# A change to a kernel

A Trainium2 kernel in raw Bass. Each change is traced through the code before it is run; then its result is given, and at the end why.

## The inputs

From the reference program:

~~~python
kernel_name = 'mk_conv_attn_hybrid_d2_conv_nchw512_r2_9337fd'
~~~

The reference program's inputs, by name, type and shape:

~~~text
x: float32 [4, 256, 32, 32]
L0_conv_gn_weight: float32 [256]
L0_conv_gn_bias: float32 [256]
L0_conv_qkv_w: float32 [768, 256]
L0_conv_qkv_b: float32 [768]
L0_conv_out_w: float32 [256, 256]
L0_conv_out_b: float32 [256]
L1_attn_qW1: float32 [256, 256]
L1_attn_qW2: float32 [256, 256]
L1_attn_kW1: float32 [256, 256]
L1_attn_kW2: float32 [256, 256]
L1_attn_vW1: float32 [256, 256]
L1_attn_vW2: float32 [256, 256]
L1_attn_aWq: float32 [256, 256]
L1_attn_aWk: float32 [256, 256]
L1_attn_aWv: float32 [256, 256]
L1_attn_Wout: float32 [256, 256]
L1_ffn_gate_w: float32 [256, 8]
L1_ffn_w1: float32 [8, 256, 1024]
L1_ffn_b1: float32 [8, 1024]
L1_ffn_w2: float32 [8, 1024, 256]
L1_ffn_b2: float32 [8, 256]
L1_ffn_ln_g: float32 [256]
L1_ffn_ln_b: float32 [256]
~~~

## The kernel

This version passes the check below. Parts that the changes do not touch are left out, as marked.

~~~python
from contextlib import ExitStack
import concourse.bass as bass
from concourse import mybir
P = 128
ALU = mybir.AluOpType
ACT = mybir.ActivationFunctionType
AXX = mybir.AxisListType.X
F32 = mybir.dt.float32
F32R = mybir.dt.float32r
I32 = mybir.dt.int32
PASSES = ((0, 0), (0, 1), (1, 0))
Q1, K1, V1, AQ, AK, SQ, VO, VA, QA, KA, VB = range(11)
# ... lines 13 to 15 left out
def hybrid_block_kernel(nc, x, q_w, k_w, v_w, oT, q_b, v_b, out_b, gn, W1, W2T, a_qk, a_vT, Wout,
# ... lines 17 to 23 left out
    TILES = TOK // P
# ... lines 25 to 29 left out
    SUB = STEP // P
    STEPS = TOK * 2 // STEP + E
    COLS = STEPS * SUB
# ... lines 33 to 45 left out
    with ctx:
# ... lines 47 to 70 left out
        gn_aff = bs("gn_aff", [P, 4])
# ... lines 72 to 138 left out
        gather_at = sb("gather_at", [P, COLS + 2 * SUB], I32)
        scatter_at = sb("scatter_at", [P, COLS], I32)
        slot_w = sb("slot_w", [P, COLS])
        before = rs("before", [P, P])
# ... lines 143 to 151 left out
        top_w = rs("top_w", [P, 2, TILES])
# ... lines 153 to 168 left out
        lo_f = rs("lo_f", [P, 2, TILES])
# ... lines 170 to 172 left out
        PICK = 8
        pick_lo = rs("pick_lo", [P, 2 * TILES, P])
        pick_hi = rs("pick_hi", [P, 2 * TILES, 2, COLS])
        one_hot = rs("one_hot", [P, 2 * TILES, COLS])
        at_f = rs("at_f", [P, COLS])
        at_g = rs("at_g", [P, COLS])
        at_s = rs("at_s", [P, COLS])
        at_m = rs("at_m", [P, COLS])
# ... lines 181 to 206 left out
        S = {}
        def signal(name):
            S[name] = sem(name)
            return S[name]
# ... lines 211 to 213 left out
        wa_in = signal("wa_in")
# ... lines 215 to 224 left out
        gn_pow_out = signal("gn_pow_out")
# ... lines 226 to 231 left out
        s_mm = signal("s_mm")
        s_max = signal("s_max")
        p_exp = signal("p_exp")
        pt_mm = signal("pt_mm")
        pt_hi = signal("pt_hi")
        pt_lo = signal("pt_lo")
        av_mm = signal("av_mm")
        t_done = signal("t_done")
        ln_in = signal("ln_in")
        ln_out = signal("ln_out")
        tn_tok = signal("tn_tok")
        tn_mm = signal("tn_mm")
        tn_hi = signal("tn_hi")
        tn_lo = signal("tn_lo")
        r_mm = signal("r_mm")
        r_act = signal("r_act")
        r_dve = signal("r_dve")
        s2_mm = signal("s2_mm")
        s2_max = signal("s2_max")
        p2_exp = signal("p2_exp")
        p2_hi = signal("p2_hi")
        p2_lo = signal("p2_lo")
        v2_done = signal("v2_done")
        av2_mm = signal("av2_mm")
        added2 = signal("added2")
        tl_in = signal("tl_in")
        tl_out = signal("tl_out")
        tl_own = signal("tl_own")
        x2_done = signal("x2_done")
        xf_norm = signal("xf_norm")
        r_ready = signal("r_ready")
        xf_ready = signal("xf_ready")
        tok_out = signal("tok_out")
        xf_out = signal("xf_out")
        xf_mm = signal("xf_mm")
        xf_col = signal("xf_col")
        g_mm = signal("g_mm")
        u_read = signal("u_read")
        own = signal("own")
        pe_end = signal("pe_end")
        act_end = signal("act_end")
        dve_end = signal("dve_end")
        pool_end = signal("pool_end")
        sp_end = signal("sp_end")
        top_done = signal("top_done")
# ... lines 277 to 283 stand in the diff
        tables = signal("tables")
        own_r = signal("own_r")
        w1_in = [signal(f"w1_in{n}") for n in range(2)]
        w2_in = [signal(f"w2_in{n}") for n in range(2)]
        b_in = [signal(f"b_in{n}") for n in range(2)]
        ws_act = signal("ws_act")
        ws_dve = signal("ws_dve")
        ws_pool = signal("ws_pool")
        g_in = [signal(f"g_in{n}") for n in range(2)]
        idx_g = signal("idx_g")
        idx_s = signal("idx_s")
        xt_mm = signal("xt_mm")
        xt_hi = signal("xt_hi")
        xt_lo = signal("xt_lo")
        h_mm = signal("h_mm")
        h_act = signal("h_act")
        h_hi = signal("h_hi")
        h_lo = signal("h_lo")
        y_mm = signal("y_mm")
        y_dve = signal("y_dve")
        y_act = signal("y_act")
        added = signal("added")
        y_free = signal("y_free")
        r_in = [signal(f"r_in{n}") for n in range(G)]
        o_mm = signal("o_mm")
        o_act = signal("o_act")
        o_dve = signal("o_dve")
        o_out = signal("o_out")
        def parts(kind, operand, half):
            return [(kind, operand, half, m) for m in range(KC)]
        R = (parts("u", 0, 0) + parts("u", 1, 0) + parts("p", 0, 0) + parts("p", 1, 0)
             + parts("u", 0, 1) + parts("u", 1, 1) + parts("u", 2, 0) + parts("p", 0, 1)
             + parts("u", 2, 1) + parts("p", 1, 1))
        R += [("v", 2, j, 0) for j in range(NT // 2)]
        RG = len(R)
        R_DVE = [sum(k != "v" for k, *_ in R[:g + 1]) for g in range(RG)]
        RD = R_DVE[-1]
        R_BANKS = (4, 5, 6, 7)
        TN_AT = 5
        H1_AT = 8
        GATE_AT = 10
        GATE_MM = {13 + n: range(2 * n, 2 * n + 2) for n in range(NT // 2)}
        GATE_READ = 17
        PE_GN = {14: 0, 18: 1}
# ... lines 328 to 344 left out
        A_IN = 8 * 16
        B_IN = 14 * 16
        @block.sync
        def _(sp):
# ... lines 349 to 352 left out
            raw_in(0, q_w, wa_in)
            raw_in(1, k_w, wa_in)
            sp.dma_start(q_bias[:, :], q_b).then_inc(wa_in, 16)
            sp.dma_start(gn_aff[:, :], gn).then_inc(wa_in, 16)
            raw_in(2, v_w, wa_in)
            raw_in(3, oT, wa_in)
            sp.dma_start(vb_col[:, :], v_b).then_inc(wa_in, 16)
            with nc.allow_non_contiguous_dma(reason="rows read by every partition"):
                sp.dma_start(o_row[:, :], out_b.to_broadcast((P, C))).then_inc(wa_in, 16)
# ... lines 362 to 364 left out
            with nc.allow_non_contiguous_dma(reason="rows read by every partition"):
                sp.dma_start(g_row[:, :], ln_g.to_broadcast((P, C))).then_inc(wb_in, 16)
                sp.dma_start(b_row[:, :], ln_b.to_broadcast((P, C))).then_inc(wb_in, 16)
# ... lines 368 to 397 left out
            def expert_load(s, n, u, first):
# ... lines 399 to 428 left out
                sp.dma_start(b2t[:, n, :], b2[bass.ds(e, 1), :].to_broadcast((P, C))).then_inc(b_in[n], 16)
# ... lines 430 to 452 left out
        def _(pool):
# ... lines 454 to 482 left out
            def last_norms(b, between_norms, affines=True):
# ... lines 484 to 488 left out
                def scale(which, h):
# ... lines 490 to 492 left out
                    own_step(g.tensor_tensor(tl_mr[:, which, c], tl_mv[:, which, c, 0], tl_r[:, which, c], ALU.mult))
                    g.tensor_tensor(tl_nb[:, which, c], tl_mr[:, which, c], minus_one[:, 0:4],
                                    ALU.mult).then_inc(tl_out, 1)
# ... lines 496 to 499 left out
                def affine(h):
                    c = slice(4 * h, 4 * h + 4)
                    pool.wait_ge(xf_norm, at(b, 2, h + 1))
                    own_step(g.tensor_tensor(xf[:, c, :], xf[:, c, :],
                                             g_row[:, :].unsqueeze(1).to_broadcast((P, 4, C)), ALU.mult))
                    g.tensor_tensor(xf[:, c, :], xf[:, c, :],
                                    b_row[:, :].unsqueeze(1).to_broadcast((P, 4, C)), ALU.add).then_inc(xf_ready, 1)
                scale(0, 0)
                scale(0, 1)
# ... lines 509 to 513 left out
                scale(1, 0)
                between_norms(2)
                scale(1, 1)
# ... lines 517 to 547 left out
            for c in range(2 * TILES // PICK):
                first = c * PICK % TILES
                pool.wait_ge(one_hots, c + 1)
                g.tensor_tensor(pick_hi[:, c * PICK:(c + 1) * PICK, 0, :], one_hot[:, c * PICK:(c + 1) * PICK, :],
                                number[:, first:first + PICK].unsqueeze(2).to_broadcast((P, PICK, COLS)),
                                ALU.mult).then_inc(pick_n, 1)
# ... lines 554 to 611 left out
        def _(act):
            a = nc.scalar
            act.wait_ge(wa_in, A_IN)
# ... lines 615 to 617 left out
            def folded_hi(n):
                act.wait_ge(w_fold, FOLD_AT[n])
                if FOLDS[n] == VA:
                    a.copy(raw_vo[:, :], bank(FOLD_BANK[n])).then_inc(vo_ready, 1)
                a.copy(flat_h[:, FOLDS[n], :], bank(FOLD_BANK[n])).then_inc(w_hi, 1)
# ... lines 623 to 625 left out
            def tail_norm(b, which, h):
                src, dst, ready = ((tok, x2, x2_done), (x2, xf, xf_norm))[which]
                act.wait_ge(tl_out, at(b, 4, 2 * which + h + 1))
                for j in range(4 * h, 4 * h + 4):
                    ins = a.activation(dst[:, j, :], src[:, j, :], ACT.Identity,
                                       bias=tl_nb[:, which, j:j + 1], scale=tl_r[:, which, j:j + 1])
# ... lines 632 to 636 left out
            def image(b, first, last):
# ... lines 638 to 678 left out
                if first:
                    for n in range(2, len(FOLDS)):
                        folded_hi(n)
                for i in range(NT):
                    if first or i > 0:
                        hi1(i)
                    if not first and i in ACT_TAIL:
                        tail_norm(b - 1, *ACT_TAIL[i])
                    if i + 2 < NT:
                        exp1(i + 2)
                    if i == 6:
                        hi_tn(0)
                def exp2(i):
                    w(s2_max, NT, i + 1)
                    if i >= 2:
                        w(p2_lo, NT, i - 1)
                    a.activation(prob[:, i % 2, :], bank(2 * (i % 2), count=2), ACT.Exp,
                                 bias=neg_max[:, i:i + 1], accum_out=row_sum[:, i:i + 1]).then_inc(p2_exp, 1)
                def hi2(i):
                    w(p2_exp, NT, i + 1)
                    if i >= 2:
                        w(av2_mm, NT, i - 1)
                    a.copy(pr[0][:, i % 2, :], prob[:, i % 2, :]).then_inc(p2_hi, 1)
                n_u = 0
                for gi, (kind, o, n, m) in enumerate(R):
                    w(r_mm, RG, gi + 1)
                    src = bank(R_BANKS[gi % 4])
                    if kind == "u":
                        if n_u >= 2:
                            prior = [j for j in range(gi) if R[j][0] == "u"][-2]
                            w(r_dve, RD, R_DVE[prior])
                        a.activation(prob[:, n_u % 2, 0:HALF], src, ACT.Silu).then_inc(r_act, 1)
                        n_u += 1
                    elif kind == "p":
                        a.copy((qs, ks)[o][0][:, m, n * HALF:(n + 1) * HALF], src).then_inc(r_act, 1)
                    else:
                        a.copy(v32[:, 2 * n:2 * n + 2, :].rearrange("p j c -> p (j c)"), src).then_inc(r_act, 1)
                    if gi == RG - 3:
                        exp2(0)
                        hi2(0)
                    if gi == TN_AT - 1:
                        hi_tn(1)
                    if not first and gi in (GATE_AT, GATE_AT + 1):
                        gate_columns(b - 1, gi - GATE_AT)
                for i in range(NT):
                    if i > 0:
                        exp2(i)
# ... lines 726 to 734 stand in the diff
                image(b, False, False)
            image(B - 1, False, True)
            act.wait_ge(xf_out, (B - 1) * 16)
            for which in range(2):
                for h in range(2):
                    tail_norm(B - 1, which, h)
            for h in range(2):
                gate_columns(B - 1, h)
            act.wait_ge(xf_col, 2 * B)
            act.sem_inc(act_end, 1)
            act.wait_ge(top_done, 2)
            a.activation(exps[:, :, :], scratch[:, 0, :, :], ACT.Exp).then_inc(exp_done, 1)
            def w_piece(s, n, u, f):
                first = isinstance(s, int) and s < 2
                if f < 4:
                    if f == 0:
                        act.wait_ge(w1_in[n], at(u, 16, 16))
                        if not first:
                            act.wait_ge(h_mm, at(s, FC, -FC))
                    dst = w1s[n][0][:, :, :].rearrange("p k f -> p (k f)")
                    src = w1r
                else:
                    if f == 4:
                        act.wait_ge(w2_in[n], at(u, 16, 16))
                        if not first:
                            act.wait_ge(y_mm, at(s, FC, -FC))
                    dst = w2s[n][0][:, :, :].rearrange("p f c -> p (f c)")
                    src = w2r
                c = slice((f % 4) * 512, (f % 4 + 1) * 512)
                a.copy(dst[:, c], src[:, n, c]).then_inc(ws_act, 1)
# ... lines 765 to 772 stand in the diff
                for n in range(2):
                    s = i * 2 + n
                    act.wait_ge(b_in[n], at(i, 32, 32))
                    if first and n == 0:
                        chunks(i, n, first, True)
                    else:
                        with act.If(act.value_load(fresh[0:1, bass.ds(s + 1, 1)], min_val=0, max_val=1) == 1):
                            chunks(i, n, first, True)
                        with act.Else():
                            act.wait_ge(ws_act, at(s, 8, 8))
                            act.sem_inc(ws_act, 8)
                            chunks(i, n, first, False)
            def chunks(i, n, first, split):
                if True:
                    s = i * 2 + n
                    for f in range(FC):
                        gi = n * FC + f
                        act.wait_ge(h_mm, at(i, 2 * FC, gi + 1))
                        if not (first and gi < 4):
                            act.wait_ge(h_lo, at(i, 2 * FC, gi - 3))
                        a.activation(h32[:, gi % 4, :], bank(gi % 4, STEP), ACT.Gelu,
                                     bias=b1t[:, n, f:f + 1]).then_inc(h_act, 1)
                        if split:
                            w_piece(s + 1, 1 - n, (i if n == 0 else i + 1), f)
                        if f == 2:
                            x_hi(s + 1, 1 - n)
                        if f == 3 and not (first and n == 0):
                            y_scale(s - 1, 1 - n, first)
            def y_scale(s, n, first):
                act.wait_ge(y_dve, at(s, 1, 1))
                if not first:
                    act.wait_ge(y_free, at(s, 1, 0))
                for h in range(SUB):
                    ins = a.activation(y_w[:, n, h, :], y_b[:, h, :], ACT.Copy,
                                       scale=slot_w[:, bass.ds(s * SUB + h, 1)])
                ins.then_inc(y_act, 1)
            steps(0, True)
            with act.Fori(1, PAIRS) as i:
                with is_live(act, i):
                    steps(i, False)
            s_end = final_step(act)
            y_scale(s_end, 1, False)
            act.wait_ge(y_act, at(s_end, 1, 1))
            act.sem_inc(act_end, 1)
            for gi in range(G):
                act.wait_ge(o_mm, gi + 1)
                a.copy(cols_out[:, gi, 0, :], bank(2 * (gi % 2))).then_inc(o_act, 1)
        def route(dve, v, first_pieces):
# ... lines 821 to 828 left out
            def wide(a):
                return a.unsqueeze(2).to_broadcast((P, TILES, E))
# ... lines 831 to 835 left out
            step(v.tensor_tensor(is_top[:, :, :, :].rearrange("p k t e -> p (k t) e"),
                                 pair(top_f).unsqueeze(2).to_broadcast((P, 2 * TILES, E)),
                                 iota[:, 0:E].unsqueeze(1).to_broadcast((P, 2 * TILES, E)), ALU.is_equal))
# ... lines 839 to 842 left out
            for k in range(2):
                step(v.tensor_tensor(scratch[:, k, :, :], exps[:, :, :], is_top[:, k, :, :], ALU.mult))
            settle()
            step(v.reciprocal(zinv[:, :], zsum[:, :]))
            step(v.tensor_reduce(pair(top_w), scratch[:, :, :, :].rearrange("p k t e -> p (k t) e"), AXX, ALU.add))
            settle()
            for k in range(2):
                step(v.tensor_tensor(top_w[:, k, :], top_w[:, k, :], zinv[:, :], ALU.mult))
# ... lines 851 to 880 left out
            settle()
            step(v.tensor_scalar(base[:, :], base[:, :], float(STEP), None, ALU.mult))
            step(v.tensor_tensor(past[:, :, :], iota[:, 0:STEPS].unsqueeze(2).to_broadcast((P, STEPS, E)),
                                 ends_t[es_][:, :].unsqueeze(1).to_broadcast((P, STEPS, E)), ALU.is_ge))
            settle()
            step(v.tensor_reduce(expert_f[:, :], past[:, :, :], AXX, ALU.add))
            settle()
            step(v.tensor_scalar(live[:, :], expert_f[:, :].rearrange("p (i n) -> p i n", n=2)[:, :, 0], float(E),
                                 None, ALU.is_lt))
            step(v.tensor_scalar(end_i[:, :], ends_t[es_][:, E - 1:E], 1.0, None, ALU.add))
            step(v.tensor_tensor(other[:, 2:STEPS], expert_f[:, 2:STEPS], expert_f[:, 0:STEPS - 2], ALU.not_equal))
            step(v.memset(fresh[:, STEPS:STEPS + 2], 0))
            step(v.memset(gather_at[:, COLS:COLS + 2 * SUB], 0))
            v.tensor_scalar(expert_of[:, :], expert_f[:, :], float(E - 1), None, ALU.min).then_inc(tables, 1)
            settle()
            step(v.tensor_single_scalar(end_i[:, :], end_i[:, :], 1, ALU.logical_shift_right))
            settle()
            step(v.tensor_scalar(last_step[:, :], end_i[:, :], 2.0, -1.0, ALU.mult, ALU.add))
            settle()
            v.scalar_tensor_tensor(fresh[:, 2:STEPS], expert_f[:, 2:STEPS], float(E), other[:, 2:STEPS],
                                   ALU.is_lt, ALU.mult).then_inc(tables, 1)
            rank = bank(0, TILES * E).rearrange("p (t e) -> p t e", e=E)
            step(v.tensor_tensor(slot_all[:, :, :], rank, prefix[src][:, :, :], ALU.add))
            settle()
            step(v.tensor_tensor(slot_all[:, :, :], slot_all[:, :, :],
                                 base[:, :].unsqueeze(1).to_broadcast((P, TILES, E)), ALU.add))
            settle()
            for k in range(2):
                step(v.tensor_tensor(scratch[:, k, :, :], slot_all[:, :, :], is_top[:, k, :, :], ALU.mult))
            settle()
            step(v.tensor_reduce(pair(slot_f), scratch[:, :, :, :].rearrange("p k t e -> p (k t) e"), AXX, ALU.add))
            settle()
            step(v.tensor_copy(pair(slot_i), pair(slot_f)))
            settle()
            step(v.tensor_single_scalar(pair(lo_i), pair(slot_i), P - 1, ALU.bitwise_and))
            step(v.tensor_single_scalar(pair(hi_i), pair(slot_i), 7, ALU.logical_shift_right))
            settle()
            step(v.tensor_copy(pair(lo_f), pair(lo_i)))
            step(v.tensor_copy(pair(hi_f), pair(hi_i)))
            settle()
            for c in range(2 * TILES // PICK):
                k, t = c * PICK // TILES, slice(c * PICK % TILES, c * PICK % TILES + PICK)
                j = slice(c * PICK, (c + 1) * PICK)
                v.tensor_tensor(one_hot[:, j, :], iota[:, 0:COLS].unsqueeze(1).to_broadcast((P, PICK, COLS)),
# ... lines 925 to 935 stand in the diff
            step(v.tensor_scalar(at_f[:, :], bank(2)[:, 0:COLS], -1.0, None, ALU.add))
            settle()
            step(v.tensor_scalar(gather_at[:, 0:COLS], at_f[:, :], 0.0, None, ALU.max))
            step(v.tensor_scalar(at_m[:, :], at_f[:, :], 0.0, float(SKIP), ALU.is_lt, ALU.mult))
            settle()
            v.tensor_tensor(scatter_at[:, :], at_f[:, :], at_m[:, :], ALU.add).then_inc(tables, 1)
        @block.vector
        def _(dve):
            v = nc.vector
            count = [0]
            before_turn = [0]
            def step(ins):
                count[0] += 1
                ins.then_inc(own, 1)
            def settle():
                dve.wait_ge(own, before_turn[0] + count[0])
            def settle_aggr():
                settle()
# ... lines 954 to 960 stand in the diff
                    v.tensor_scalar(vb_wide[:, k, :], ones[:, :], vb_col[:, k:k + 1], None,
                                    ALU.mult).then_inc(vb_ready, 1)
            def folded_lo(n):
                dve.wait_ge(w_hi, HI_AT[n])
                v.tensor_tensor(flat_l[:, FOLDS[n], :], bank(FOLD_BANK[n]), flat_h[:, FOLDS[n], :].bitcast(F32),
                                ALU.subtract).then_inc(w_lo, 1)
            def group_stats(b, at_bank, part):
                def w(s, per, n):
                    dve.wait_ge(s, at(b, per, n))
                if part == 0:
                    w(x_in, 16, 16)
                    for k in range(KC):
                        for h in range(2):
                            step(v.bn_stats(gn_bn[:, k, h, :], xn[:, k, h * HALF:(h + 1) * HALF]))
                    settle_aggr()
                    for k in range(KC):
                        ins = v.bn_aggr(gn_mv[:, k, :], gn_bn[:, k, :, :].rearrange("p h s -> p (h s)"))
                    ins.then_inc(gn_stat, 1)
                elif part == 1:
                    w(gn_mm, 2, 1)
                    step(v.tensor_copy(gn_avg[:, :, :],
                                       bank(at_bank)[:, 0:2 * KC].rearrange("p (k s) -> p k s", k=KC)))
                    settle()
                    step(v.tensor_tensor(gn_d[:, :], gn_mv[:, :, 0], gn_avg[:, :, 0], ALU.subtract))
                    settle()
                    v.tensor_tensor(gn_d2[:, :], gn_d[:, :], gn_d[:, :], ALU.mult).then_inc(gn_stat, 1)
                elif part == 2:
                    w(gn_mm, 2, 2)
                    v.scalar_tensor_tensor(gn_var[:, :], bank(at_bank)[:, 8:8 + KC], GN_EPS, gn_avg[:, :, 1],
                                           ALU.add, ALU.add).then_inc(gn_pow_in, 1)
                else:
                    w(gn_pow_out, 1, 1)
                    step(v.tensor_tensor(gn_s[:, :], gn_r[:, :], gn_aff[:, 0:KC], ALU.mult))
                    settle()
                    step(v.tensor_tensor(gn_t[:, :], gn_avg[:, :, 0], gn_s[:, :], ALU.mult))
                    settle()
                    step(v.tensor_tensor(gn_t[:, :], gn_aff[:, KC:2 * KC], gn_t[:, :], ALU.subtract))
                    settle()
            def group_apply(b, k):
                v.tensor_scalar(xn[:, k, :], xn[:, k, :], gn_s[:, k:k + 1], gn_t[:, k:k + 1],
                                ALU.mult, ALU.add).then_inc(xn_done, 1)
            def group_lo(b, k):
                dve.wait_ge(xn_hi, at(b, KC, k + 1))
                v.tensor_tensor(xs[1][:, k, :], xn[:, k, :], xs[0][:, k, :].bitcast(F32),
                                ALU.subtract).then_inc(xn_lo, 1)
            def tail_add(b, h):
# ... lines 1007 to 1030 left out
            def image(b, first, last):
# ... lines 1032 to 1056 left out
                def out1(i):
# ... lines 1058 to 1062 left out
                    v.scalar_tensor_tensor(tok[:, i, :], bank(6 + i % 2)[:, 0:C], row_inv[:, i:i + 1],
                                           tok[:, i, :], ALU.mult, ALU.add).then_inc(t_done, 1)
# ... lines 1065 to 1071 left out
                def norm1(i):
                    w(ln_out, NT, i + 1)
                    v.tensor_scalar(tn[:, i, :], tok[:, i, :], ln_mv[:, i, 0:1], ln_r[:, i:i + 1],
                                    ALU.subtract, ALU.mult).then_inc(tn_tok, 1)
# ... lines 1076 to 1098 left out
                if first:
# ... lines 1100 to 1102 left out
                    for n in range(2, len(FOLDS)):
                        folded_lo(n)
# ... lines 1105 to 1124 left out
                for gi, (kind, o, n, m) in enumerate(R):
# ... lines 1126 to 1135 left out
                    elif kind == "p":
                        v.tensor_tensor((qs, ks)[o][1][:, m, c], bank(R_BANKS[gi % 4]),
                                        (qs, ks)[o][0][:, m, c].bitcast(F32), ALU.subtract).then_inc(r_dve, 1)
                    if gi == TN_AT - 1:
                        lo_tn(1)
                    if not last and gi in DVE_GN:
                        group_stats(b + 1, GN_BANK, DVE_GN[gi])
                    if not first and gi == GATE_READ:
                        gate_read(b - 1)
                settle()
                v.memset(spare[:, :], 0.0).then_inc(u_read, 1)
                def max2(i):
                    w(s2_mm, NT, i + 1)
                    v.tensor_reduce(neg_max[:, i:i + 1], bank(2 * (i % 2), count=2), AXX, ALU.max,
                                    negate=True).then_inc(s2_max, 1)
                def lo2(i):
                    w(p2_hi, NT, i + 1)
                    v.tensor_tensor(pr[1][:, i % 2, :], prob[:, i % 2, :], pr[0][:, i % 2, :].bitcast(F32),
                                    ALU.subtract).then_inc(p2_lo, 1)
                def values2(i):
                    w(p2_exp, NT, i + 1)
                    if i >= 2:
                        w(av2_mm, NT, i - 1)
                    step(v.reciprocal(row_inv[:, i:i + 1], row_sum[:, i:i + 1]))
                    settle()
                    step(v.tensor_scalar(vk[0][:, i % 2, :], v32[:, i, :], row_inv[:, i:i + 1], None, ALU.mult))
                    settle()
                    v.scalar_tensor_tensor(vk[1][:, i % 2, :], v32[:, i, :], row_inv[:, i:i + 1],
                                           vk[0][:, i % 2, :].bitcast(F32), ALU.mult,
                                           ALU.subtract).then_inc(v2_done, 1)
                max2(0)
                w(r_act, RG, RG - 3)
                values2(0)
                lo2(0)
                max2(1)
                for i in range(NT):
                    if i > 0:
                        w(r_act, RG, RG - 3 + i // 2)
                        values2(i)
                        lo2(i)
                    if i + 2 < NT:
                        max2(i + 2)
                    if not last:
                        if i in (1, 2):
# ... lines 1180 to 1195 stand in the diff
            dve.wait_ge(w_fold, 4)
            v.tensor_tensor(o_row[:, :], bank(7, C), o_row[:, :], ALU.add).then_inc(w_lo, 1)
            image(0, True, False)
            before_turn[0], count[0] = before_turn[0] + count[0], 0
            start = before_turn[0]
            with dve.Fori(1, B - 1) as b:
                before_turn[0] = at(b - 1, OWN_IMAGE, start)
                image(b, False, False)
                assert count[0] == OWN_IMAGE, count[0]
            before_turn[0], count[0] = start + (B - 2) * OWN_IMAGE, 0
            image(B - 1, False, True)
            settle()
            def tops(tiles):
                for t in tiles:
                    step(v.max(top8[:, t, :], logits[:, t, :]))
                settle()
                for t in tiles:
                    step(v.max_index(top_i[:, t, :], top8[:, t, :], logits[:, t, :]))
            tail_add(B - 1, 0)
            tail_stats(B - 1, 0, 0)
            tail_add(B - 1, 1)
            tail_stats(B - 1, 0, 1)
            tail_stats(B - 1, 1, 0)
            tops(range(0, NT))
            tail_stats(B - 1, 1, 1)
            tops(range(NT, 2 * NT))
            for h in range(2):
                c = slice(4 * h, 4 * h + 4)
                dve.wait_ge(xf_norm, 2 * (B - 1) + h + 1)
                step(v.tensor_tensor(xf[:, c, :], xf[:, c, :],
                                     g_row[:, :].unsqueeze(1).to_broadcast((P, 4, C)), ALU.mult))
                settle()
                v.tensor_tensor(xf[:, c, :], xf[:, c, :],
                                b_row[:, :].unsqueeze(1).to_broadcast((P, 4, C)), ALU.add).then_inc(xf_ready, 1)
            tops(range(2 * NT, 3 * NT))
            gate_read(B - 1)
            settle()
            tops(range(3 * NT, 4 * NT))
            settle()
            dve.sem_inc(dve_end, 1)
            ends(dve, 1, (pe_end, act_end, sp_end, pool_end))
            W_AT = (0, 1, 3, 4)
            def w_piece(s, n, u, f):
                first = isinstance(s, int) and s < 2
                if f == 0:
                    dve.wait_ge(w1_in[n], at(u, 16, 16))
                    if not first:
                        dve.wait_ge(h_mm, at(s, FC, -FC))
                dve.wait_ge(ws_act, at(s, 8, f + 1))
                c = slice(f * 512, (f + 1) * 512)
                v.tensor_tensor(w1s[n][1][:, :, :].rearrange("p k f -> p (k f)")[:, c], w1r[:, n, c],
                                w1s[n][0][:, :, :].rearrange("p k f -> p (k f)")[:, c].bitcast(F32),
                                ALU.subtract).then_inc(ws_dve, 1)
            def first_pieces():
                for f in range(4):
                    w_piece(0, 0, 0, f)
# ... lines 1252 to 1257 left out
            def y_bias(s, n, first):
# ... lines 1259 to 1261 left out
                ins = v.tensor_tensor(y_b[:, :, :], bank(4 + n).rearrange("p (h c) -> p h c", h=SUB),
                                      b2t[:, n:n + 1, :].to_broadcast((P, SUB, C)), ALU.add)
# ... lines 1264 to 1277 left out
            def chunks(i, n, first, split):
                if True:
                    s = i * 2 + n
                    for f in range(FC):
# ... lines 1282 to 1291 left out
                        if split and f in W_AT:
                            w_piece(s + 1, 1 - n, (i if n == 0 else i + 1), W_AT.index(f))
# ... lines 1294 to 1307 left out
        def _(pe):
# ... lines 1309 to 1323 left out
            def group_average(b, at_bank, part):
                pe.wait_ge(gn_stat, at(b, 2, part + 1))
                if part == 0:
                    t.matmul(bank(at_bank)[:, 0:2 * KC], same_group[:, :],
                             gn_mv[:, :, :].rearrange("p k s -> p (k s)"),
                             start=True, stop=True).then_inc(gn_mm, 1)
                else:
                    t.matmul(bank(at_bank)[:, 8:8 + KC], same_group[:, :], gn_d2[:, :],
                             start=True, stop=True).then_inc(gn_mm, 1)
# ... lines 1333 to 1363 left out
            def image(b, first, last):
# ... lines 1365 to 1440 left out
                for gi, (kind, o, n, m) in enumerate(R):
# ... lines 1442 to 1447 left out
                    if not last and gi in PE_GN:
                        if not first:
                            pe.wait_ge(xf_col, at(b - 1, 2, 2))
                        group_average(b + 1, GN_BANK, PE_GN[gi])
# ... lines 1452 to 1469 left out
                    out = bank(R_BANKS[gi % 4])
                    if kind == "u":
                        for k in range(KC):
                            ins = three(out, weight(Q1 + o, k, m),
                                        [a[:, k, n * HALF:(n + 1) * HALF] for a in xs], k == 0, k == KC - 1)
                    elif kind == "p":
                        for k in range(KC):
                            three(out, weight(AQ + o, k, m),
                                  [a[:, k, n * HALF:(n + 1) * HALF] for a in xs], k == 0, False)
                        for k in range(KC):
                            ins = three(out, weight(QA + o, k, m),
                                        [a[:, k, n * HALF:(n + 1) * HALF] for a in us[o % 2]], False, k == KC - 1)
                    else:
                        for h in range(2):
                            j = 2 * n + h
                            for k in range(KC):
                                three(out[:, h * C:(h + 1) * C], [a[:, k, j * P:(j + 1) * P] for a in xs],
                                      weight_row(VA, k), k == 0, False)
                            for k in range(KC):
                                ins = three(out[:, h * C:(h + 1) * C], [a[:, k, j * P:(j + 1) * P] for a in us[0]],
                                            weight_row(VB, k), False, k == KC - 1)
                    ins.then_inc(r_mm, 1)
                def mix2(i):
                    w(p2_lo, NT, i + 1)
                    w(v2_done, NT, i + 1)
                    if i == 0:
                        w(r_act, RG, RG)
                        w(r_dve, RD, RD)
                    for j in range(NT):
                        ins = three(bank(4 + j // 2)[:, j % 2 * C:(j % 2 + 1) * C],
                                    [a[:, i % 2, j * P:(j + 1) * P] for a in pr],
                                    [a[:, i % 2, :] for a in vk], i == 0 and j % 2 == 0, i == NT - 1,
                                    skip_group_check=True)
                    ins.then_inc(av2_mm, 1)
                scores(1, ks, qs, s2_mm)
                for i in range(NT):
                    if i + 2 < NT:
                        w(p2_exp, NT, i + 1)
                        scores(i + 2, ks, qs, s2_mm)
                    if i >= NT - 2 and not last:
                        if i == NT - 2:
                            w(p2_exp, NT, NT - 1)
                            pe.wait_ge(xn_lo, at(b + 1, KC, KC))
                        project(b + 1, i - (NT - 2))
# ... lines 1514 to 1522 stand in the diff
                for k in range(KC):
                    ins = t.matmul(bank(6)[:, m:m + 1], raw[:, 1, k * C + m * P:k * C + (m + 1) * P],
                                   q_bias[:, k:k + 1], start=(k == 0), stop=(k == KC - 1))
            ins.then_inc(w_fold, 1)
            pe.wait_ge(vb_ready, KC)
            for k in range(KC):
                ins = t.matmul(bank(7, C), vb_wide[:, k, :], raw[:, 3, k * C:(k + 1) * C],
                               start=(k == 0), stop=(k == KC - 1))
            ins.then_inc(w_fold, 1)
            pe.wait_ge(w_lo, 1)
            image(0, True, False)
            with pe.Fori(1, B - 1) as b:
                image(b, False, False)
            image(B - 1, False, True)
            pe.wait_ge(p2_exp, B * NT)
            gate_turn(B - 1)
            gate(B - 1, range(NT))
            pe.wait_ge(g_mm, B)
            pe.sem_inc(pe_end, 1)
            pe.wait_ge(top_done, 3)
            pe.wait_ge(num_done, 3)
            flat = either[:, :, :].rearrange("p t e -> p (t e)")
            t.matmul(bank(0, TILES * E), before[:, :], flat, start=True, stop=True)
# ... lines 1546 to 1553 stand in the diff
            pe.wait_ge(tables, 4)
            def x_turn(s, n, u):
                pe.wait_ge(g_in[n], at(u, SUB * 16, SUB * 16))
                if not (isinstance(s, int) and s == 0):
                    pe.wait_ge(xt_lo, at(s, 1, 0))
                for k in range(KC):
                    for h in range(SUB):
                        ins = t.transpose(bank(6)[:, k * STEP + h * P:k * STEP + (h + 1) * P],
                                          xg[:, n, h, k * P:(k + 1) * P], ident[:, :])
                ins.then_inc(xt_mm, 1)
            def first_product(i, s, n, f, new):
                gi = n * FC + f
                if f == 0:
                    pe.wait_ge(xt_lo, at(s, 1, 1))
                    pe.wait_ge(ws_dve, at(s, 4, 4))
                if not (new and gi < 4):
                    pe.wait_ge(h_act, at(i, 2 * FC, gi - 3))
                for k in range(KC):
                    ins = three(bank(gi % 4, STEP), [a[:, k, f * P:(f + 1) * P] for a in w1s[n % 2]],
                                [a[:, k, :] for a in xt[n % 2]], k == 0, k == KC - 1)
                ins.then_inc(h_mm, 1)
            def second_product(i, s, n, f, new):
                gi = n * FC + f
                pe.wait_ge(h_lo, at(i, 2 * FC, gi + 1))
                if f % 2 == 0:
                    pe.wait_ge(ws_act, at(s, 8, 5 + f // 2))
                    pe.wait_ge(ws_pool, at(s, 4, 1 + f // 2))
                if f == 0:
                    if not new:
                        pe.wait_ge(y_dve, at(s, 1, -1))
                for h in range(SUB):
                    ins = three(bank(4 + n)[:, h * C:(h + 1) * C], [a[:, f, h * P:(h + 1) * P] for a in hs],
                                [a[:, f, :] for a in w2s[n]], f == 0 and h == 0, f == FC - 1,
                                skip_group_check=True)
                ins.then_inc(y_mm, 1)
            AHEAD = 3
            x_turn(0, 0, 0)
            for f in range(AHEAD):
                first_product(0, 0, 0, f, True)
            def steps(i, first):
                for gi in range(2 * FC):
                    n, f = gi // FC, gi % FC
                    s = i * 2 + n
                    if f == 1:
                        x_turn(s + 1, 1 - n, (i if n == 0 else i + 1))
# ... lines 1599 to 1658 left out
~~~

## The check

Each version is built for the chip and then run in the instruction-level simulator with its race detector on. The run must end, and the outputs must be finite and agree with the reference within bounds. A version can fail by a data race, a semaphore race, a deadlock, NaN or inf, wrong values, a read of memory that it has not written, or a refusal by the build. The simulator fills memory that was never written with NaN and refuses most reads of bytes that still belong to an earlier tile.

## Change 1, to the kernel above

~~~diff
--- before.py
+++ after.py
@@ -277,7 +277,9 @@
         exp_done = signal("exp_done")
         rank_mm = signal("rank_mm")
         one_hots = signal("one_hots")
+        pick_rows = signal("pick_rows")
         pick_w = signal("pick_w")
+        pick_w_act = signal("pick_w_act")
         pick_n = signal("pick_n")
         pick_mm = signal("pick_mm")
         num_done = signal("num_done")
@@ -726,9 +728,9 @@
                         hi2(i)
                     if not last and i in (2, 3):
                         norm_hi(b + 1, i - 2)
-            folded_hi(0)
             for k in range(KC):
                 norm_hi(0, k)
+            folded_hi(0)
             folded_hi(1)
             image(0, True, False)
             with act.Fori(1, B - 1) as b:
@@ -765,8 +767,14 @@
             def x_hi(s, n):
                 act.wait_ge(xt_mm, at(s, 1, 1))
                 a.copy(xt[n][0][:, :, :].rearrange("p k t -> p (k t)"), bank(6)).then_inc(xt_hi, 1)
-            for f in range(8):
-                w_piece(0, 0, 0, f)
+            for c in range(1, 2 * TILES // PICK, 2):
+                act.wait_ge(one_hots, c + 1)
+                for j in range(c * PICK, (c + 1) * PICK):
+                    ins = a.activation(pick_hi[:, j, 1, :], one_hot[:, j, :], ACT.Copy,
+                                       scale=top_w[:, j // TILES, j % TILES:j % TILES + 1])
+                ins.then_inc(pick_w_act, 1)
+                w_piece(0, 0, 0, c - 1)
+                w_piece(0, 0, 0, c)
             act.wait_ge(tables, 4)
             x_hi(0, 0)
             def steps(i, first):
@@ -925,11 +933,13 @@
                                 hi_f[:, k, t].unsqueeze(2).to_broadcast((P, PICK, COLS)),
                                 ALU.is_equal).then_inc(one_hots, 1)
                 v.tensor_tensor(pick_lo[:, j, :], iota[:, :].unsqueeze(1).to_broadcast((P, PICK, P)),
-                                lo_f[:, k, t].unsqueeze(2).to_broadcast((P, PICK, P)), ALU.is_equal)
-                dve.wait_ge(one_hots, c + 1)
-                v.tensor_tensor(pick_hi[:, j, 1, :], one_hot[:, j, :],
-                                top_w[:, k, t].unsqueeze(2).to_broadcast((P, PICK, COLS)),
-                                ALU.mult).then_inc(pick_w, 1)
+                                lo_f[:, k, t].unsqueeze(2).to_broadcast((P, PICK, P)),
+                                ALU.is_equal).then_inc(pick_rows, 1)
+                if c % 2 == 0:
+                    dve.wait_ge(one_hots, c + 1)
+                    v.tensor_tensor(pick_hi[:, j, 1, :], one_hot[:, j, :],
+                                    top_w[:, k, t].unsqueeze(2).to_broadcast((P, PICK, COLS)),
+                                    ALU.mult).then_inc(pick_w, 1)
             first_pieces()
             dve.wait_ge(pick_mm, 2 * TILES)
             v.tensor_copy(slot_w[:, :], bank(2)[:, COLS:2 * COLS]).then_inc(tables, 1)
@@ -954,7 +964,7 @@
                 v.memset(spare[:, :], 0.0)
             flat_h = wh[:, :, :, :].rearrange("p w k c -> p w (k c)")
             flat_l = wl[:, :, :, :].rearrange("p w k c -> p w (k c)")
-            def first_block_weights():
+            def bias_columns():
                 dve.wait_ge(c_made, CONSTANTS)
                 dve.wait_ge(wa_in, A_IN)
                 for k in range(KC):
@@ -1180,16 +1190,14 @@
                             group_apply(b + 1, i - 1)
                         if i in (3, 4):
                             group_lo(b + 1, i - 3)
-            group_stats(0, 3, 0)
-            first_block_weights()
-            group_stats(0, 3, 1)
-            group_stats(0, 3, 2)
-            group_stats(0, 3, 3)
+            for part in range(4):
+                group_stats(0, 3, part)
             for k in range(KC):
                 group_apply(0, k)
-            folded_lo(0)
+            bias_columns()
             for k in range(KC):
                 group_lo(0, k)
+            folded_lo(0)
             dve.wait_ge(w_fold, 3)
             v.tensor_copy(s_bias[:, :], bank(6)[:, 0:KC]).then_inc(w_lo, 1)
             folded_lo(1)
@@ -1514,9 +1522,9 @@
                     mix2(i)
             pe.wait_ge(c_made, CONSTANTS)
             group_average(0, 3, 0)
+            group_average(0, 3, 1)
             pe.wait_ge(w_hi, 1)
             fold(4, raw[:, 0, :], raw[:, 1, :])
-            group_average(0, 3, 1)
             fold(5, raw[:, 2, :], raw[:, 3, :])
             pe.wait_ge(w_hi, 2)
             for m in range(KC):
@@ -1546,8 +1554,10 @@
             t.matmul(bank(1, TILES * E), ones[:, :], flat, start=True, stop=True).then_inc(rank_mm, 1)
             for j in range(2 * TILES):
                 if j % PICK == 0:
-                    pe.wait_ge(pick_w, j // PICK + 1)
-                    pe.wait_ge(pick_n, j // PICK + 1)
+                    c = j // PICK
+                    pe.wait_ge(pick_rows, c + 1)
+                    pe.wait_ge(pick_n, c + 1)
+                    pe.wait_ge((pick_w, pick_w_act)[c % 2], c // 2 + 1)
                 t.matmul(bank(2, 2 * COLS), pick_lo[:, j, :],
                          pick_hi[:, j, :, :].rearrange("p a c -> p (a c)"),
                          start=(j == 0), stop=(j == 2 * TILES - 1)).then_inc(pick_mm, 1)
~~~

### Trace

1. Hunks in order.
 - Signals: `pick_rows` and `pick_w_act` are added.
 - ACT start: `folded_hi(0)` moves behind `norm_hi(0, k)`.
 - ACT routing: the eight `w_piece(0, 0, 0, f)` calls are interleaved with activations that write `pick_hi[:, j, 1, :]` for odd chunks.
 - DVE `route`: `pick_lo` now increments `pick_rows`, and the weight product runs only for even c.
 - DVE: `first_block_weights` becomes `bias_columns`.
 - DVE start: the four `group_stats` parts run together, the call with the `c_made` and `wa_in` waits moves behind `group_apply`, and `folded_lo(0)` moves behind `group_lo`.
 - PE start: `group_average(0, 3, 1)` moves ahead of `pe.wait_ge(w_hi, 1)`.
 - PE pick loop: three waits per chunk, on `pick_rows`, `pick_n` and one of `(pick_w, pick_w_act)`.

2. New semaphore counts. `tops(range(3 * NT, 4 * NT))` covers the last tiles, so TILES = 4·NT. ACT's `neg_max`/`prob` loops and `xf` in two halves of four tiles give NT = 8, so TILES = 32, 2·TILES = 64 and there are 8 chunks of PICK = 8. DVE increments `pick_w` at c = 0, 2, 4, 6, reaching 4. ACT's `range(1, 8, 2)` increments `pick_w_act` at c = 1, 3, 5, 7, reaching 4. PE at c = 0 waits `pick_w` ≥ 1, at c = 1 `pick_w_act` ≥ 1, at c = 4 `pick_w` ≥ 3, and at c = 7 `pick_w_act` ≥ 4. Each count is met by exactly the chunk it needs. Each new semaphore has one incrementing engine.

3. Does every w piece still run, in order? c = 1 gives pieces 0 and 1, c = 3 gives 2 and 3, c = 5 gives 4 and 5, and c = 7 gives 6 and 7. The f == 0 wait on `w1_in` and the f == 4 wait on `w2_in` are both still reached. `ws_act` reaches 8 as before.

4. Can ACT read `one_hot` or `top_w` too early? ACT waits `one_hots` ≥ c + 1, which the DVE write of chunk c raises on completion. `top_w` is last written by `step(v.tensor_tensor(top_w[:, k, :], ...))`, and several `settle()` calls stand between that and the first `one_hots`. Those waits on `own_r` mean `top_w` had landed before `one_hots` could rise. For c = 5, j = 40..47, `top_w[:, 1, 8:9]` is the first scale, matching DVE's k = 1, t = slice(8, 16). The scale is a [P, 1] operand on the same partitions as the input, a form the Trainium skill's ScalarE page allows. The accesses are ordered.

5. Writers of `pick_hi`: the pool writes index 0 of the middle dimension, ACT and DVE index 1, for disjoint chunks. PE waits on all of them. `pick_lo` used to be covered by the later DVE product; for odd chunks `pick_rows` covers it now. Any earlier tenant of those bytes is behind DVE's own waits, through `one_hots`.

6. Is there a cycle in routing? DVE's chunk loop waits only on its own `one_hots`, then `first_pieces` waits on `ws_act`. ACT needs `one_hots` and the weight DMAs. PE needs both producers. No producer waits on `pick_mm` before chunk 7 is produced, so nothing circles.

7. Start-up progress. PE issues average 0, then waits `gn_stat` ≥ 2 inside average 1. DVE reaches that count in part 1 from `gn_mm` ≥ 1, without any fold. Part 2 needs `gn_mm` ≥ 2, which average 1 supplies. DVE then applies, ACT's `norm_hi` proceeds, and ACT goes on to `folded_hi(0)`. PE's `w_hi` ≥ 1 guard stands before the first printed fold both before and after. It therefore has to be met by ACT's early left-out lines, since `folded_hi` itself needs `w_fold`. `vb_ready` now comes after `group_apply`, and nothing ahead of it on DVE waits for it. No cycle is visible.

8. Bank 3 at start-up: average 1 writes columns 8 onward only after `gn_stat` ≥ 2. That is raised after DVE's `step`/`settle` copy of columns 0 to 2·KC. No collision there.

9. Which waits travelled with the moved call? The function holds `dve.wait_ge(c_made, CONSTANTS)` and `dve.wait_ge(wa_in, A_IN)`. Before the change it stood between parts 0 and 1, so parts 1 to 3 ran behind `wa_in`. Now it stands after part 3 and after `group_apply`. Does any part read something loaded under `wa_in`? Part 3 does: `gn_s = gn_r * gn_aff[:, 0:KC]` and `gn_t = gn_aff[:, KC:2 * KC] - gn_t`. The writer is `sp.dma_start(gn_aff[:, :], gn).then_inc(wa_in, 16)`. Part 3's only cross-engine wait is `w(gn_pow_out, 1, 1)`.

10. Is `gn_aff` ordered through another engine? The former second path was PE: `pe.wait_ge(w_hi, 1)` preceded average 1, and ACT begins with `act.wait_ge(wa_in, A_IN)`. The last-but-one hunk moves average 1 ahead of that wait, so `gn_mm` ≥ 2 no longer implies `wa_in`. PE's remaining waits are `c_made` and `gn_stat`; `gn_stat` comes from DVE. `x_in` is a separate semaphore for x. The Trainium skill's DMA page says DMAs on one issuing engine do not complete in FIFO order, and here x's load is issued before `gn_aff`'s, so x having landed says nothing of `gn_aff`. The pool's power step sits in left-out lines; its printed role is to answer `gn_pow_in`, and no printed pool line waits on `wa_in`. On the printed lines, the DMA write of `gn_aff` and DVE's read are unordered.

11. What else relied on the moved wait? `vb_col` and `ones` are read inside `bias_columns`, behind its waits, and `o_row` is used later. Only `gn_aff` lost its cover.

12. Weighing. The routing half is consistent. The start-up half removes both orderings between the `gn_aff` load and part 3. The small load has probably landed by then in time, so wrong values or NaN are less likely to be met first than the detector reporting an unordered write and read. The remaining doubt is a `wa_in` wait in the unseen pool or constant-building lines. The forecast is a data race on `gn_aff`.

Verdict before the run: it fails with a data race (chance of passing: 10 in 100).

### Result

The version failed with a data race.

~~~text
RaceCondition: Single-core race (core 0)
READ(gn_aff) without proper synchronization with prior op WRITE(gn_aff) that updates wa_in to 64, but this READ only waited on wa_in >= 0. The prior op is SDMA packets on HWDGE queue of SP (qSPDynamicHW) engines 0,1,2,3,4,5,6,7,8,9,10,11,12,13,14,15 (#4 on engine 0).
Prior Instruction I-56 :  SP DMACopy out=[dt.float32@gn_aff_set:[[4, 128], [1, 4]]] in=[dt.float32@in_gn_set:[[4, 128], [1, 4]]] queue=qSPDynamicHW mode=Copy oob_is_err=True cce_op=AluOpType.bypass single_packet=False ant_dge_precooked=True  update:S[wa_in]+=16
Current Instruction I-2370 : DVE TensorTensor wait:S[gn_pow_out]>=1 out=[dt.float32@gn_s_set:[[2, 128], [1, 2]]] in=[dt.float32@gn_r_set:[[2, 128], [1, 2]], dt.float32@gn_aff_set:[[4, 128], [1, 2]]] op=AluOpType.mult  update:S[own]++1
~~~

## Trying a fix

Steps 9 and 10 found this: I-56 writes `gn_aff` under `wa_in`, while I-2370, the first product of part 3, waits only on `gn_pow_out`. A repair by `wa_in` must supply the full `A_IN` count before part 3, since an intermediate count does not identify this load.

~~~diff
--- before.py
+++ after.py
@@ -1191,6 +1191,8 @@
                         if i in (3, 4):
                             group_lo(b + 1, i - 3)
-            for part in range(4):
+            for part in range(3):
                 group_stats(0, 3, part)
+            dve.wait_ge(wa_in, A_IN)
+            group_stats(0, 3, 3)
             for k in range(KC):
                 group_apply(0, k)
~~~

Eight transfers raise `wa_in` to 128, which is `A_IN`, so both reads of `gn_aff` in part 3 follow its load. SP issues these loads without a printed wait on DVE, so no cycle appears. The `own` count is unchanged, and parts 0 to 2 remain free of the wait. The remaining risk is a hidden fault in the moved folds or the routing split, whose printed counts agree. Chance of passing: 86 in 100.

The patched version passed the check.

The pass confirms that part 3's reads of `gn_aff` are now ordered behind their load; the patched version was not run on a chip. The patch cures the fault and keeps every hunk of the change. Part 3 now also waits for the seven other loads on `wa_in`. The body of `raw_in` is left out; one transfer per call agrees with `A_IN = 8 * 16` and with the 64 that the message gives for the `gn_aff` load, the fourth in order. A semaphore for `gn_aff` alone would avoid that. The `wa_in` wait left in `bias_columns` is now redundant; its `c_made` wait is a separate one. No hunk was tested alone.

## Why change 1 failed

A read of data that SP loaded must be ordered after the load's completion, by a wait on the reading engine or through another engine that has waited. The Trainium skill's DMA page gives the rule: completion is not FIFO per issuing engine, and only the full increment shows that the data has landed. Before the change, the helper's wait between parts 0 and 1 protected part 3.

On a chip. The same code gives the read no such wait, so stale scales are possible there; this was not run.

The trace in hindsight. Steps 9 and 10 decided it and hold. Recounted: KC = 2, since the failing read takes two of the four `gn_aff` columns; 64 picks make 8 chunks, four on each of `pick_w` and `pick_w_act`, as step 2 has it. Step 7 inferred from unseen ACT lines how `w_hi` first rises, and step 10 left the pool's power step open; the message settles the latter, since no path the checker counted carried `wa_in`. Step 12's ranking of the detector above wrong values was a likelihood and held. The patched version keeps the routing and pick changes and passed, which agrees with steps 2 to 6 in the simulator.

To carry over. When a helper that contains semaphore waits is moved later, list every access between its old and new place and check each against the work those waits covered, DMA loads included, and count indirect cover through another engine whose own wait the same change moves.
